# A change to a kernel

A Trainium2 kernel in raw Bass. Each change is traced through the code before it is run; then its result is given, and at the end why.

## The inputs

The reference program's inputs, by name, type and shape:

~~~text
x: float32 [1250, 512]
src: int32 [41250]
dst: int32 [41250]
edge_attr_512: float32 [41250, 512]
L0_gnn_virt_h: float32 [1, 512]
L0_gnn_virt_edge_index: int32 [2, 1]
L0_gnn_Wq: float32 [512, 512]
L0_gnn_Wk: float32 [512, 512]
L0_gnn_Wv: float32 [512, 512]
L0_gnn_bn_gamma: float32 [512]
L0_gnn_bn_beta: float32 [512]
L0_mix_w_qkv: float32 [512, 1536]
L0_mix_w_out: float32 [512, 512]
L0_mix_b_out: float32 [512]
L0_ffn_gate_w: float32 [8, 512]
L0_ffn_w1: float32 [8, 512, 128]
L0_ffn_b1: float32 [8, 128]
L0_ffn_w2: float32 [8, 128, 512]
L0_ffn_b2: float32 [8, 512]
L0_ffn_sw1: float32 [512, 512]
L0_ffn_sb1: float32 [512]
L0_ffn_sw2: float32 [512, 512]
L0_ffn_sb2: float32 [512]
L1_gnn_Wm: float32 [512, 512]
L1_gnn_bm: float32 [512]
L1_gnn_Wu: float32 [512, 1024]
L1_gnn_bu: float32 [512]
L1_gnn_gamma: float32 [512]
L1_gnn_beta: float32 [512]
L1_mix_qkv_w: float32 [1536, 512]
L1_mix_qkv_b: float32 [1536]
L1_mix_out_w: float32 [512, 512]
L1_mix_out_b: float32 [512]
L1_mix_ln_gamma: float32 [512]
L1_mix_ln_beta: float32 [512]
L1_ffn_attn_w: float32 [512, 1]
L1_ffn_attn_b: float32 [1]
L1_ffn_gate_w: float32 [512, 8]
L1_ffn_gate_b: float32 [8]
L1_ffn_w1: float32 [8, 512, 256]
L1_ffn_b1: float32 [8, 256]
L1_ffn_w2: float32 [8, 256, 512]
L1_ffn_b2: float32 [8, 512]
~~~

## The kernel

This version passes the check below. Parts that the changes do not touch are left out, as marked.

~~~python
import concourse.bass as bass
from concourse import mybir
from contextlib import ExitStack
import numpy as np
F32 = mybir.dt.float32
F32R = mybir.dt.float32r
BF16 = mybir.dt.bfloat16
FP16 = mybir.dt.float16
I32 = mybir.dt.int32
U32 = mybir.dt.uint32
U16 = mybir.dt.uint16
ALU = mybir.AluOpType
ACT = mybir.ActivationFunctionType
AX = mybir.AxisListType
ds = bass.ds
N = 1250
D = 512
E = 41250
H = 8
DH = D // H
P = 125
NT = N // P
NP = NT // 2
KT = D // 128
EC = 128
GC = 6
# ... lines 27 to 33 stand in the diff
        self.nc, self.ctx = nc, ctx
        self.banks = ctx.enter_context(nc.psum_tensor("banks", [128, 8, 512], F32))
        self.sems = []
    def sem(self, name):
        self.sems.append(self.nc.alloc_semaphore(name=name))
        return self.sems[-1]
    def clear(self):
        self.nc.clear_and_free_semaphores(self.sems)
        self.nc.all_engine_barrier()
# ... lines 43 to 284 stand in the diff
        for dram, hi, lo in pieces:
            rows = min(max(1, STAGE // hi.shape[-1]), hi.shape[1])
            self.pieces += [((dram, r, rows), hi[:, r:r + rows], lo[:, r:r + rows])
                            for r in range(0, hi.shape[1], rows)] if len(hi.shape) == 3 else [((dram, 0, 0), hi, lo)]
        self.stage = sb(f"{name}_stage", [128, stages, STAGE], F32)
        self.s_in = [k.sem(f"s_{name}_w_in{b}") for b in range(stages)]
        self.s_hi = k.sem(f"s_{name}_w_hi")
        self.s_lo = k.sem(f"s_{name}_w_lo")
    def view(self, n):
        hi = self.pieces[n][1]
        rows, size = hi.shape[0], hi.free_size()
        flat = self.stage[:rows, n % self.stages, 0:size]
        return flat if len(hi.shape) == 2 else flat.rearrange("p (a b) -> p a b", b=hi.shape[-1])
    def load(self, sp, *chosen, first=0, last=None):
        for n, ((dram, r, rows), _, _) in list(enumerate(self.pieces))[first:last]:
            if n >= self.stages:
                sp.wait_ge(self.s_lo, n - self.stages + 1)
# ... lines 302 to 306 left out
    def high(self, act):
        for n, (_, hi, _) in enumerate(self.pieces):
            act.wait_ge(self.s_in[n % self.stages], 16 * (n // self.stages + 1))
            act.copy(hi, self.view(n)).then_inc(self.s_hi, 1)
    def low(self, dve):
        for n, (_, hi, lo) in enumerate(self.pieces):
            dve.wait_ge(self.s_hi, n + 1)
            dve.tensor_tensor(lo, self.view(n), hi.bitcast(F32), ALU.subtract).then_inc(self.s_lo, 1)
    def split(self, pool):
        for n, (_, hi, lo) in enumerate(self.pieces):
            pool.wait_ge(self.s_in[n % self.stages], 16 * (n // self.stages + 1))
            pool.tensor_copy(hi, self.view(n)).then_inc(self.s_hi, 1)
            pool.wait_ge(self.s_hi, n + 1)
            pool.tensor_tensor(lo, self.view(n), hi.bitcast(F32), ALU.subtract).then_inc(self.s_lo, 1)
    def wait(self, pe, pieces=None):
        pe.wait_ge(self.s_lo, pieces or len(self.pieces))
def product(pe, out, lhs, rhs, at, terms, first=True, last=True):
    n = 0
    for term in terms:
        for a, b in ((0, 0), (0, 1), (1, 0)):
            l, r = at(lhs[a], rhs[b], term)
            n += 1
            ins = pe.matmul(out, l, r, start=first and n == 1, stop=last and n == 3 * len(terms))
    return ins
class Normed:
    def __init__(self, k, sb, name, x, mean, rstd, ident, bank, affine=None):
        self.k, self.x, self.mean, self.rstd, self.ident, self.bank = k, x, mean, rstd, ident, bank
        self.affine = affine
        self.xn = sb(f"{name}_xn", [P, 2, D], F32)
        self.hi = sb(f"{name}_hi", [128, KT, 2, P], F32R)
        self.lo = sb(f"{name}_lo", [128, KT, 2, P], F32R)
# ... lines 338 to 340 left out
        self.s_hi = k.sem(f"s_{name}_hi")
        self.s_lo = k.sem(f"s_{name}_lo")
# ... lines 343 to 368 left out
    def high(self, act, i, used=None, value=0, step=0, halves=(0, 1)):
        for h in halves:
            act.wait_ge(self.s_xt, 2 * i + h + 1)
            if used is not None:
                act.wait_ge(used, value + step * h)
            act.copy(self.hi[:, :, h, :], self.psum(h)).then_inc(self.s_hi, 1)
    def low(self, dve, i):
        for h in range(2):
            dve.wait_ge(self.s_xt, 2 * i + h + 1)
            dve.wait_ge(self.s_hi, 2 * i + h + 1)
            dve.tensor_tensor(self.lo[:, :, h, :], self.psum(h), self.hi[:, :, h, :].bitcast(F32),
                              ALU.subtract).then_inc(self.s_lo, 1)
    def wait(self, pe, i):
        pe.wait_ge(self.s_lo, 2 * i + 2)
# ... lines 383 to 386 left out
def chain(eng, sem, start=0):
    n = [start]
    def link(ins):
        n[0] += 1
        ins.then_inc(sem, 1)
        eng.wait_ge(sem, n[0])
    return link
class Stats:
    def __init__(self, k, sb, name, x, mean, rstd, again=None):
        self.x, self.mean, self.rstd, self.again = x, mean, rstd, again
        self.stats = sb(f"{name}_stats", [P, NT, k.nc.vector.BN_STATS_DIM], F32)
        self.mv = sb(f"{name}_mv", [P, NT, 2], F32)
        self.var = sb(f"{name}_var", [P, 2, NT], F32)
        self.s_bn = k.sem(f"s_{name}_bn")
# ... lines 401 to 403 left out
    def tile(self, dve, t, landed=None):
        if landed is not None:
            dve.wait_ge(landed, t * 16 + 16)
        dve.bn_stats(flat(self.stats, t), flat(self.x, t)).then_inc(self.s_bn, 1)
# ... lines 408 to 410 left out
    def finish(self, dve):
        mean, rstd, again, mv, var = self.mean, self.rstd, self.again, self.mv, self.var
        dve.wait_ge(self.s_bn, NT)
        for t in range(NT):
            dve.bn_aggr(mv[:, t, :], self.stats[:, t, :]).then_inc(self.s_ag, 1)
        dve.wait_ge(self.s_ag, NT)
        link = chain(dve, self.s_st)
# ... lines 418 to 428 left out
    def root(self, act):
        act.wait_ge(self.s_st, 2)
        act.activation(self.var[:, 1, :], self.var[:, 0, :], ACT.Sqrt).then_inc(self.s_sq, 1)
        if self.again is not None:
            act.wait_ge(self.s_st, 6)
            act.activation(self.var[:, 1, :], self.var[:, 0, :], ACT.Sqrt).then_inc(self.s_sq, 1)
def attention_phase(k, x, y, mean, rstd, counts, counts_d, ident, Wq, Wk, Wv):
    nc = k.nc
    banks = k.banks
    with ExitStack() as ctx:
        def sb(name, shape, dt):
            return ctx.enter_context(nc.sbuf_tensor(name, shape, dt))
# ... lines 441 to 443 left out
        with ExitStack() as inner:
# ... lines 445 to 464 left out
            def _(sp):
                w.load(sp)
                late.load(sp)
                sp.dma_start(counts_d.rearrange("t p a d -> p t a d"), counts[:, :, :, :]).then_inc(s_stc, 16)
                sp.wait_ge(s_stc, 16)
            @block.gpsimd
            def _(pool):
                pool.memset(vs[:, :, :, DH:DH + 1], 1.0).then_inc(s_one, 1)
                late.split(pool)
            @block.tensor
            def _(pe):
                xt.transposes(pe, 0)
                w.wait(pe, len(w.pieces) // 2)
                with pe.Fori(0, NP) as i:
                    xt.wait(pe, i)
                    xt.transposes(pe, i + 1)
                    for a in range(4):
                        pe.wait_ge(s_kl, 4 * i + a + 1)
                        product(pe, banks[:, 2 + a % 2, 0:2 * P], wk, xt.parts(), feature_tile(a),
                                range(KT)).then_inc(s_kp, 1)
                    w.wait(pe)
                    for h in range(2):
                        pe.wait_ge(s_vc, 2 * i + h + 1)
                        ins = product(pe, banks[:P, 4 + h, :], xt.parts(), wv, half_of(h), range(KT))
                        ins.then_inc(s_vp, 1)
# ... lines 490 to 533 left out
        on = sb("on", [P, 2, D // 2], F32)
# ... lines 535 to 548 left out
        block = ctx.enter_context(nc.Block())
# ... lines 550 to 644 left out
        def _(dve):
# ... lines 646 to 655 left out
            def divide(i, q):
                dve.wait_ge(s_ot, H * i + HG * (q + 1))
                out = banks[:P, 0:2, 0:HG * (DH + 1)].rearrange("p g (h d) -> p g h d", d=DH + 1)
                first = 6 * (2 * i + q)
# ... lines 660 to 681 left out
            with dve.Fori(0, NP) as i:
                clip(i, 0)
                for n in range(NU):
# ... lines 685 to 689 left out
                    cnt = counts[:, ds(2 * i, 2), 2 * u:2 * u + 2, :].rearrange("p g j d -> p j g d")
# ... lines 691 to 708 left out
def mix_phase(k, name, x, y, mean, rstd, ident, mask_in, head_cols, head_rows, wqkv, qkv_b, q_cols, wout, out_b, affine=None, base=None,
              norm=None):
    nc, banks = k.nc, k.banks
    with ExitStack() as ctx:
        def sb(nm, shape, dt):
            return ctx.enter_context(nc.sbuf_tensor(f"{name}_{nm}", shape, dt))
        def sem(nm):
            return k.sem(f"s_{name}_{nm}")
# ... lines 717 to 726 left out
        with ExitStack() as inner:
# ... lines 728 to 739 left out
            stats = Stats(k, sbi, f"{name}s", x, base[0], base[1], again=rstd) if base else None
# ... lines 741 to 757 left out
            s_one, s_f, s_w, s_wh = sem("one"), sem("f"), sem("w"), sem("wh")
# ... lines 759 to 792 left out
            def _(pool):
                pool.memset(ones[:, :], 1.0).then_inc(s_one, 1)
                late.split(pool)
                if norm:
                    pool.sem_inc(s_ba, 1)
                    pool.memset(sums_sq[:, :], 0.0).then_inc(s_ba, 1)
                    with pool.Fori(0, NP) as i:
                        for h in range(2):
                            pool.wait_ge(s_ba, 2 * i + h + 2)
                            pool.wait_ge(s_bs, 2 * i + h + 1)
                            pool.tensor_tensor(sums_sq[:, :], sums_sq[:, :], sq[:, h, :], ALU.add).then_inc(s_ba, 1)
            @block.tensor
            def _(pe):
# ... lines 806 to 828 left out
                def sums(i):
                    for h in range(2):
                        pe.wait_ge(s_kl, 2 * i + h + 1)
                        pe.wait_ge(s_vl, 2 * i + h + 3)
                        for j in range(KT):
                            c = slice(128 * j, 128 * (j + 1))
                            for a, b in ((vh, kh), (vh, kl), (vl, kh)):
                                pe.matmul(banks[:, 6, c], a[:, h, c], b[:, h, c], start=False, stop=False,
                                          skip_group_check=True)
# ... lines 838 to 856 left out
            def _(act):
# ... lines 858 to 861 left out
                with act.Fori(0, NP) as i:
                    for h in range(2):
                        if bias:
                            act.wait_ge(s_kb, 2 * i + h + 1)
                            src = kb[:, h, :]
                        else:
                            act.wait_ge(s_kp, 2 * i + h + 1)
                            src = banks[:P, 2 + h, :]
# ... lines 870 to 973 left out
        block = ctx.enter_context(nc.Block())
        def tile(a, t):
            return a[:, ds(t, 1), :].rearrange("p a f -> p (a f)")
# ... lines 977 to 1117 left out
def flat(a, t):
    return a[:, ds(t, 1), :].rearrange("p a f -> p (a f)")
def plain(a, b, c):
    return a[:, c, :], b[:, c, :]
def experts_phase(k, x, mean, rstd, ident, sel, gate_w, w1, sw1, w2, sw2, b1_cols, b2_rows):
    nc, banks = k.nc, k.banks
    EX, FT = 8, 12
    with ExitStack() as ctx:
        def sb(nm, shape, dt):
            return ctx.enter_context(nc.sbuf_tensor(f"moe_{nm}", shape, dt))
        def sem(nm):
            return k.sem(f"s_moe_{nm}")
        v1 = [sb(f"v1{a}", [128, KT, 1024], F32R) for a in range(2)]
# ... lines 1131 to 1145 left out
        stats = Stats(k, sb, "st1", x, mean, rstd)
# ... lines 1147 to 1159 left out
        s_ct = sem("ct")
# ... lines 1161 to 1168 left out
        block = ctx.enter_context(nc.Block())
# ... lines 1170 to 1172 left out
        def _(sp):
            sp.dma_start(b1[:, :], b1_cols).then_inc(s_bl, 16)
            sp.dma_start(hp[0:EX, :, :].rearrange("p a b -> p (a b)"), sel[:, 0:4 * P]).then_inc(s_bl, 16)
            sp.dma_start(hr[0:EX, :, :].rearrange("p a b -> p (a b)"), sel[:, 4 * P:8 * P]).then_inc(s_bl, 16)
            sp.dma_start(g1[0:EX, 0:2, :, :].rearrange("p a b c -> p (a b c)")[:, 0:EX * 128 - 8 * P],
                         sel[:, 8 * P:EX * 128]).then_inc(s_bl, 16)
            w.load(sp)
            late.load(sp)
        @block.gpsimd
        def _(pool):
            pool.iota(iota8[:, :], [[1, EX]], base=0, channel_multiplier=0,
                      allow_small_or_imprecise_dtypes=True).then_inc(s_c0, 1)
            late.split(pool)
# ... lines 1186 to 1273 left out
                def link(ins):
                    n[0] += 1
                    ins.then_inc(s_gs, 1)
                    dve.wait_ge(s_gs, LINKS * i + n[0])
# ... lines 1278 to 1327 left out
def graph_phase(k, x, y, mean, rstd, ident, deg, counts_d, esum_d, wm, wu, bias_rows, gamma, beta):
    nc, banks = k.nc, k.banks
    with ExitStack() as ctx:
        def sb(nm, shape, dt):
            return ctx.enter_context(nc.sbuf_tensor(f"gn_{nm}", shape, dt))
        def sem(nm):
            return k.sem(f"s_gn_{nm}")
# ... lines 1335 to 1348 left out
        at = [sb(f"at{a}", [128, KT, 2, P], F32R) for a in range(2)]
# ... lines 1350 to 1353 left out
        stats = sb("stats", [P, NT, nc.vector.BN_STATS_DIM], F32)
# ... lines 1355 to 1364 left out
        s_at = sem("at")
# ... lines 1366 to 1373 left out
        block = ctx.enter_context(nc.Block())
# ... lines 1375 to 1400 left out
        def _(pool):
            late.split(pool)
            pool.wait_ge(s_row, 32)
            with pool.Fori(0, NT) as t:
                pool.tensor_tensor(flat(y, t), flat(y, t), row[:, 1, :], ALU.add).then_inc(s_yb, 1)
        @block.tensor
        def _(pe):
# ... lines 1408 to 1424 left out
            with pe.Fori(0, NP) as i:
# ... lines 1426 to 1448 left out
                for h in range(2):
                    out = banks[:P, 4 + h, :]
                    product(pe, out, xt.parts(), wus, half_of(h), range(KT), last=False)
                    product(pe, out, mt, wus, lambda a, b, c: (a[:, c, h, :], b[:, KT + c, :]), range(KT), first=False,
                            last=False)
# ... lines 1454 to 1491 left out
        def _(dve):
# ... lines 1493 to 1565 left out
            for t in range(NT):
                dve.bn_aggr(mv[:, t, :], stats[:, t, :]).then_inc(s_bs, 1)
# ... lines 1568 to 1584 left out
def pooled_phase(k, x, mean, rstd, ident, attn_w, attn_b, gate_w, gate_b, w1, b1_cols, w2, b2, out):
    nc, banks = k.nc, k.banks
    EX, HT, TOP = 8, 2, 2
    with ExitStack() as ctx:
        def sb(nm, shape, dt):
            return ctx.enter_context(nc.sbuf_tensor(f"po_{nm}", shape, dt))
        def sem(nm):
            return k.sem(f"s_po_{nm}")
# ... lines 1593 to 1595 left out
        with ExitStack() as inner:
# ... lines 1597 to 1615 left out
            stats = Stats(k, sbi, "st3", x, mean, rstd)
            s_in, s_c, s_x, s_m, s_w, s_s = sem("in"), sem("c"), sem("x"), sem("m"), sem("w"), sem("s")
            s_pa, s_se = sem("pa"), sem("se")
            s_all, s_e, s_pl, s_gl, s_ge, s_gb = sem("all"), sem("e"), sem("pl"), sem("gl"), sem("ge"), sem("gb")
            block = inner.enter_context(nc.Block())
            @block.sync
            def _(sp):
                sp.dma_start(aw[:, :], attn_w.partition_broadcast(P)).then_inc(s_in, 16)
                sp.dma_start(ab[:, :], attn_b.partition_broadcast(P)).then_inc(s_in, 16)
                sp.dma_start(gw[:, :, :], gate_w.rearrange("(c p) e -> p c e", p=128)).then_inc(s_in, 16)
                sp.dma_start(gb[:, :], gate_b.partition_broadcast(1)).then_inc(s_in, 16)
            @block.gpsimd
            def _(pool):
                pool.memset(ones[:, :], 1.0)
                pool.iota(iota8[:, :], [[1, EX]], base=0, channel_multiplier=0,
                          allow_small_or_imprecise_dtypes=True).then_inc(s_c, 1)
                pool.wait_ge(s_in, 64)
                for t in range(NT):
                    pool.wait_ge(s_x, t + 1)
                    if t >= 2:
                        pool.wait_ge(s_w, t - 1)
                    pool.tensor_tensor(xw[:, t % 2, :], xa[:, t, :], aw[:, :], ALU.mult).then_inc(s_m, 1)
                pool.wait_ge(s_s, 4)
                pool.partition_all_reduce(glob[:, :], top[:, 0:1], 128, bass.bass_isa.ReduceOp.max).then_inc(s_all, 1)
            @block.vector
            def _(dve):
# ... lines 1642 to 1644 left out
                for t in range(NT + 2):
                    if t < NT:
                        dve.tensor_scalar(xa[:, t, :], x[:, t, :], mean[:, t:t + 1], rstd[:, t:t + 1], ALU.subtract,
                                          ALU.mult).then_inc(s_x, 1)
                    if t >= 2:
                        dve.wait_ge(s_m, t - 1)
                        dve.tensor_reduce(sc[:, 0, t - 2:t - 1], xw[:, t % 2, :], AX.X, ALU.add).then_inc(s_w, 1)
# ... lines 1652 to 1658 left out
                dve.wait_ge(s_all, 1)
                link(dve.tensor_scalar(top[:, 1:2], glob[:, :], -1.0, None, ALU.mult))
                dve.wait_ge(s_e, 1)
                dve.tensor_reduce(esum[:, :], sc[:, 1, :], AX.X, ALU.add).then_inc(s_se, 1)
# ... lines 1663 to 1679 left out
                for j, seen in ((0, r1[:, 3]), (1, r1[:, 4])):
                    best, least = r0[:, 3 + j:4 + j], r0[:, 5:6]
# ... lines 1682 to 1697 left out
            def _(act):
                stats.root(act)
                act.wait_ge(s_s, 5)
                act.activation(sc[:, 1, :], sc[:, 0, :], ACT.Exp, bias=top[:P, 1:2]).then_inc(s_e, 1)
                act.wait_ge(s_s, 10)
                act.activation(r1[:, 2], r1[:, 1], ACT.Exp).then_inc(s_ge, 1)
            @block.tensor
            def _(pe):
                pe.wait_ge(s_c, 1)
                pe.wait_ge(s_e, 1)
                pe.wait_ge(s_pa, NT)
                for c in range(KT):
                    pe.matmul(banks[:, 0, c:c + 1], acc[:, c * 128:(c + 1) * 128], ones[:, 0:1], start=True, stop=True)
                pe.wait_ge(s_se, 1)
                pe.matmul(banks[:, 1, 0:1], ones[:, :], esum[:, :], start=True, stop=True).then_inc(s_pl, 1)
                pe.wait_ge(s_s, 7)
                for c in range(KT):
                    ins = pe.matmul(banks[0:1, 2, 0:EX], pl[:, c:c + 1], gw[:, c, :], start=c == 0, stop=c == KT - 1)
                ins.then_inc(s_gl, 1)
                pe.wait_ge(s_gb, 1)
                pe.matmul(banks[:P, 3, 0:TOP], ones[0:1, 0:P], gn[:, :], start=True, stop=True).then_inc(s_gb, 1)
        FT = TOP * HT
        v1 = [sb(f"v1{a}", [128, KT, FT * 128], F32R) for a in range(2)]
# ... lines 1721 to 1739 left out
        s_b1, s_one = sem("b1"), sem("one")
# ... lines 1741 to 1747 left out
        block = ctx.enter_context(nc.Block())
        @block.sync
        def _(sp):
            e = [sp.value_load(chosen[0:1, j:j + 1], min_val=0, max_val=EX - 1) for j in range(TOP)]
            for j in range(TOP):
                sp.dma_start(b1[:, j * HT:(j + 1) * HT], b1_cols[ds(e[j], 1)].rearrange("a p f -> (a p) f"))\
                  .then_inc(s_b1, 16)
            w.load(sp, e)
            with sp.Fori(0, NT) as t:
                sp.wait_ge(s_y, TOP * t + TOP + 2)
                sp.dma_start(out[ds(t * P, P), :], flat(x, t)).then_inc(s_out, 16)
            sp.wait_ge(s_out, NT * 16)
# ... lines 1760 to 1782 left out
        def _(act):
# ... lines 1784 to 1787 left out
            with act.Fori(0, NP) as i:
                for f in range(FT):
# ... lines 1790 to 1794 left out
                    act.copy(ht[0][:, f, :, :].rearrange("p h n -> p (h n)"), hf[:, f % 2, :]).then_inc(s_hh, 1)
# ... lines 1796 to 1801 left out
        def _(dve):
# ... lines 1803 to 1808 left out
            with dve.Fori(0, NP) as i:
                xt.rows(dve, i + 1)
                for f in range(FT):
                    dve.wait_ge(s_hh, FT * i + f + 1)
                    dve.tensor_tensor(ht[1][:, f, :, :].rearrange("p h n -> p (h n)"), hf[:, f % 2, :],
                                      ht[0][:, f, :, :].bitcast(F32).rearrange("p h n -> p (h n)"),
                                      ALU.subtract).then_inc(s_hl, 1)
                xt.low(dve, i + 1)
                for n in range(2 * TOP):
# ... lines 1818 to 1822 left out
                    dve.scalar_tensor_tensor(flat(x, t), eo[:, n % 2, :], gcol[:, j:j + 1], flat(x, t), ALU.mult,
                                             ALU.add).then_inc(s_y, 1)
def graph_transformer(nc, x_in, src, dst, edge_attr, ident_in, mask_in, head_cols, head_rows, sel_in, mean_in,
                      wq, wk, wv, bn_gamma, bn_beta, mix0_wqkv, mix0_wout, mix0_bout,
                      f0_gate, f0_w1, f0_sw1, f0_w2, f0_sw2, f0_b1, f0_b2,
                      gn_wm, gn_wu, gn_bias, gn_gamma, gn_beta,
                      mix1_wqkv, mix1_b, mix1_bq, mix1_wout, mix1_bout, mix1_gamma, mix1_beta,
                      f1_attn_w, f1_attn_b, f1_gate_w, f1_gate_b, f1_w1, f1_b1, f1_w2, f1_b2, out):
    counts_d = nc.dram_tensor("edge_counts", [NT, P, NT, P], U16).ap()
    esum_d = nc.dram_tensor("edge_sums", [NT, P, D], F32).ap()
    with ExitStack() as ctx:
        k = Kernel(nc, ctx)
        ident = k.keep("ident", [128, 128], F32)
        mean = k.keep("mean", [P, NT], F32)
# ... lines 1837 to 1843 stand in the diff
            with ExitStack() as inner:
                def sb(name, shape, dt):
# ... lines 1846 to 1857 stand in the diff
                      norm=(mean_in, bn_gamma, bn_beta))
            x, y = y, x
            experts_phase(k, x, mean, rstd, ident, sel_in, f0_gate, f0_w1, f0_sw1, f0_w2, f0_sw2, f0_b1, f0_b2)
            k.clear()
            mix_phase(k, "mix1", x, y, mean, again, ident, mask_in, head_cols, head_rows, mix1_wqkv, mix1_b, mix1_bq, mix1_wout, mix1_bout,
                      affine=(mix1_gamma, mix1_beta), base=(mean, rstd))
            graph_phase(k, x, y, mean, rstd, ident, deg, counts_d, esum_d, gn_wm, gn_wu, gn_bias, gn_gamma, gn_beta)
            pooled_phase(k, y, mean, rstd, ident, f1_attn_w, f1_attn_b, f1_gate_w, f1_gate_b, f1_w1, f1_b1, f1_w2, f1_b2, out)
def lay_out(i):
    def swap(name, *axes):
        return i[name].transpose(*axes) if axes else i[name].T
    def edges(name, pad):
        a = np.pad(i[name], (0, G * GE - E), constant_values=pad)
        return a.reshape(G * GC, EC).T
    bm, bu = i["L1_gnn_bm"], i["L1_gnn_bu"]
    zero = np.zeros_like(bm)
    return {
        "x": i["x"],
        "src": edges("src", 4095),
        "dst": edges("dst", N),
        "edge_attr": np.pad(i["edge_attr_512"], ((0, G * GE - E), (0, 0))),
# ... lines 1879 to 1883 left out
        "mean_of_nodes": np.full((128, 128), 1.0 / N, np.float32),
# ... lines 1885 to 1915 left out
~~~

## The check

Each version is built for the chip and then run in the instruction-level simulator with its race detector on. The run must end, and the outputs must be finite and agree with the reference within bounds. A version can fail by a data race, a semaphore race, a deadlock, NaN or inf, wrong values, a read of memory that it has not written, or a refusal by the build. The simulator fills memory that was never written with NaN and refuses most reads of bytes that still belong to an earlier tile.

## Change 1, to the kernel above

~~~diff
--- before.py
+++ after.py
@@ -27,7 +27,9 @@
 GE = GC * EC
 G = -(-E // GE)
 STAGE = 2 * D
-POOL_LO = (0, 1, 3, 4)
+CH = G * GC
+UP = 3
+WIN = 64
 EPS = 1e-5
 class Kernel:
     def __init__(self, nc, ctx):
@@ -43,242 +45,230 @@
         self.sems = []
     def keep(self, name, shape, dt):
         return self.ctx.enter_context(self.nc.sbuf_tensor(name, shape, dt))
-def edge_phase(k, src, dst, edge_attr, counts, esum_d, deg, ident, x_in, x, stats):
+def edge_phase(k, src, dst, edge_attr, counts, esum_d, deg, ident, ident_in, x_in, x, stats):
     nc = k.nc
     ctx = ExitStack()
     with ctx:
         def sb(name, shape, dt):
             return ctx.enter_context(nc.sbuf_tensor(name, shape, dt))
         SW = 418
-        idx_i = sb("idx_i", [128, 2, G * GC], I32)
-        dst_f = sb("dst_f", [128, G * GC], F32)
-        src_f = sb("src_f", [128, G * GC], F32)
-        gext = sb("gext", [128, 2, G], F32)
-        gall = sb("gall", [128, 2, G], F32)
-        tcol = sb("tcol", [1, 2, NT, G], F32)
-        gnum = sb("gnum", [1, 2, NT, G], F32)
-        tmask = sb("tmask", [1, 3, NT, G], F32)
-        tlim = sb("tlim", [1, 6, NT], F32)
-        tab = sb("tab", [1, 3, NT], I32)
+        NS = 2 * UP
+        CP = CH // 3
+        W2 = 2 * NT
+        SHIFT = 16 * CH
+        wins = ((0, WIN), (WIN, P))
+        idx_i = sb("idx_i", [128, 2, CH], I32)
+        dst_f = sb("dst_f", [128, 2 * CH], F32)
+        src_f = sb("src_f", [128, 2 * CH], F32)
+        cext = sb("cext", [CP, 2, 3], F32)
+        wlim = sb("wlim", [CP, 2, W2, 3], F32)
+        cnum = sb("cnum", [CP, 2, W2, 3], F32)
+        wmask = sb("wmask", [CP, 3, W2, 3], F32)
+        wext = sb("wext", [CP, 2 * W2], F32)
+        wcol = sb("wcol", [2 * W2, 1], F32)
+        span = sb("span", [1, 8, NT, 2], F32)
+        ni = sb("ni", [1, 2, NT], I32)
+        nf = sb("nf", [1, 6, NT], F32)
+        tab = sb("tab", [1, 4, NT], I32)
         iota_s = sb("iota_s", [128, 3 * SW], FP16)
-        iota_t = sb("iota_t", [128, NT, P + 1], FP16)
-        raw = sb("raw", [128, GC, D], F32)
-        e_hi = sb("e_hi", [128, GC, D], F32R)
-        e_lo = sb("e_lo", [128, GC, D], F32R)
-        oh_s = sb("oh_s", [128, GC, 3 * SW], BF16)
-        oh_d = sb("oh_d", [128, GC, P + 1], F32R)
+        raw = sb("raw", [128, NS, D], F32)
+        oh_s = sb("oh_s", [128, NS, 3 * SW], BF16)
+        oh_d = sb("oh_d", [128, NS, WIN], F32)
         oh_db = oh_d[:, :, :].bitcast(BF16).rearrange("p c (n two) -> p c n two", two=2)[:, :, :, 1]
-        zero_b = sb("zero_b", [128, D], BF16)
-        ct = sb("ct", [128, 3 * SW], F32)
-        es = sb("es", [P, D], F32)
-        s_idx = k.sem("s_idx")
+        ct = sb("ct", [P, 3 * SW], F32)
+        es = sb("es", [P, 2, D], F32)
+        s_const = k.sem("s_const")
+        s_dstin = k.sem("s_dstin")
+        s_srcin = k.sem("s_srcin")
         s_iota = k.sem("s_iota")
         s_big = k.sem("s_big")
+        s_dst = k.sem("s_dst")
+        s_rows = k.sem("s_rows")
         s_prep = k.sem("s_prep")
-        s_all = k.sem("s_all")
+        s_wt = k.sem("s_wt")
         s_tab = k.sem("s_tab")
-        s_raw = [k.sem(f"s_raw{c}") for c in range(GC)]
-        s_hi = [k.sem(f"s_hi{c}") for c in range(GC)]
-        s_lo = [k.sem(f"s_lo{c}") for c in range(GC)]
-        s_oh = [k.sem(f"s_oh{c}") for c in range(GC)]
-        s_use = [k.sem(f"s_use{c}") for c in range(GC)]
+        s_raw = [k.sem(f"s_raw{c}") for c in range(NS)]
+        s_oh = [k.sem(f"s_oh{c}") for c in range(NS)]
+        s_use = [k.sem(f"s_use{c}") for c in range(NS)]
         s_fin = k.sem("s_fin")
         s_ct = k.sem("s_ct")
         s_es = k.sem("s_es")
-        s_ste = k.sem("s_ste")
+        s_ste = [k.sem(f"s_ste{b}") for b in range(2)]
         s_x = k.sem("s_x")
-        s_xu = k.sem("s_xu")
         s_tr = k.sem("s_tr")
         s_tre = k.sem("s_tre")
         banks = k.banks
         block = ctx.enter_context(nc.Block())
         edge_h = edge_attr.rearrange("(c p) f -> c p f", p=EC)
         def visits(eng, t):
-            v0 = eng.value_load(tab[0:1, 0, ds(t, 1)], min_val=0, max_val=NT * G)
-            v1 = eng.value_load(tab[0:1, 1, ds(t, 1)], min_val=1, max_val=NT * G)
+            v0 = eng.value_load(tab[0:1, 0, t:t + 1], min_val=0, max_val=NT * CH)
+            v1 = eng.value_load(tab[0:1, 1, t:t + 1], min_val=1, max_val=NT * CH)
             return v0, v1
+        def first_chunks(eng, t):
+            return [eng.value_load(tab[0:1, 2 + w, t:t + 1], min_val=0, max_val=2 * SHIFT) for w in range(2)]
         @block.sync
         def _(sp):
-            sp.dma_start(idx_i[:, 0, :], src).then_inc(s_idx, 16)
-            sp.dma_start(idx_i[:, 1, :], dst).then_inc(s_idx, 16)
+            sp.dma_start(idx_i[:, 1, :], dst).then_inc(s_dstin, 16)
+            sp.dma_start(idx_i[:, 0, :], src).then_inc(s_srcin, 16)
             sp.wait_ge(s_tab, 1)
-            with sp.Fori(0, NT) as t:
+            for t in range(NT):
                 v0, v1 = visits(sp, t)
-                shift = sp.value_load(tab[0:1, 2, ds(t, 1)], min_val=0, max_val=2 * NT * G)
+                at = first_chunks(sp, t)
                 with sp.Fori(v0, v1) as v:
-                    g = sp.snap(nc.s_assert_within(v + shift - NT * G, 0, G - 1))
-                    for c in range(GC):
-                        sp.wait_ge(s_lo[c], v + 1)
-                        sp.dma_start(raw[:, c, :], edge_h[ds(GC * g + c, 1), :, :].rearrange("a p f -> (a p) f"))\
-                          .then_inc(s_raw[c], 16)
-            sp.wait_ge(s_ste, NT * 16 + 16)
-            sp.wait_ge(s_x, NT * 16 + 16)
+                    for j in range(UP):
+                        for w in range(2):
+                            c = 2 * j + w
+                            n = sp.snap(UP * v + at[w] + (j - SHIFT))
+                            g = sp.snap(nc.s_assert_within(n - (n > CH - 1) * (n - (CH - 1)), 0, CH - 1))
+                            sp.wait_ge(s_use[c], v + 1)
+                            sp.dma_start(raw[:, c, :], edge_h[ds(g, 1), :, :].rearrange("a p f -> (a p) f"))\
+                              .then_inc(s_raw[c], 16)
+            for b in range(2):
+                sp.wait_ge(s_ste[b], NP * 16)
         @block.gpsimd
         def _(pool):
-            pool.iota(tcol[:, 0, :, :], [[P, NT], [0, G]], base=0, channel_multiplier=0,
+            pool.iota(wlim[:, 0, :, :].rearrange("p (t w) c -> p t w c", w=2), [[P, NT], [WIN, 2], [0, 3]], base=0,
+                      channel_multiplier=0, allow_small_or_imprecise_dtypes=True)
+            pool.iota(wlim[:, 1, :, :].rearrange("p (t w) c -> p t w c", w=2), [[P, NT], [P - WIN, 2], [0, 3]],
+                      base=WIN, channel_multiplier=0, allow_small_or_imprecise_dtypes=True)
+            pool.iota(cnum[:, 0, :, :], [[0, W2], [-CP, 3]], base=CH, channel_multiplier=-1,
                       allow_small_or_imprecise_dtypes=True)
-            pool.iota(tcol[:, 1, :, :], [[P, NT], [0, G]], base=P, channel_multiplier=0,
-                      allow_small_or_imprecise_dtypes=True)
-            pool.iota(gnum[:, 0, :, :], [[0, NT], [1, G]], base=1, channel_multiplier=0,
-                      allow_small_or_imprecise_dtypes=True)
-            pool.iota(gnum[:, 1, :, :], [[0, NT], [-1, G]], base=G, channel_multiplier=0,
+            pool.iota(cnum[:, 1, :, :], [[0, W2], [CP, 3]], base=1, channel_multiplier=1,
                       allow_small_or_imprecise_dtypes=True).then_inc(s_iota, 1)
-            pool.wait_ge(s_prep, 5)
-            pool.partition_all_reduce(gall[:, :, :].rearrange("p a g -> p (a g)"),
-                                      gext[:, :, :].rearrange("p a g -> p (a g)"), 128,
-                                      bass.bass_isa.ReduceOp.max).then_inc(s_all, 1)
             pool.iota(iota_s[:, :], [[1, 3 * SW]], base=0, channel_multiplier=0,
-                      allow_small_or_imprecise_dtypes=True)
-            pool.iota(iota_t[:, :, :], [[P, NT], [1, P + 1]], base=0, channel_multiplier=0,
                       allow_small_or_imprecise_dtypes=True).then_inc(s_big, 1)
-            for c in POOL_LO:
-                pool.sem_inc(s_lo[c], 1)
-            pool.wait_ge(s_tab, 1)
-            with pool.Fori(0, NT) as t:
-                v0, v1 = visits(pool, t)
-                with pool.Fori(v0, v1) as v:
-                    for c in POOL_LO:
-                        pool.wait_ge(s_hi[c], v + 1)
-                        pool.wait_ge(s_use[c], v + 1)
-                        pool.tensor_tensor(e_lo[:, c, :], raw[:, c, :], e_hi[:, c, :].bitcast(F32),
-                                           ALU.subtract).then_inc(s_lo[c], 1)
-        @block.scalar
-        def _(act):
-            def rows_of(t):
-                act.dma_start(flat(x, t), x_in[ds(t * P, P), :]).then_inc(s_x, 16)
-            rows_of(0)
-            act.sem_inc(s_es, 1)
-            act.sem_inc(s_ste, 16)
-            act.sem_inc(s_ct, 1)
-            act.wait_ge(s_tab, 1)
-            with act.Fori(0, NT) as t:
-                v0, v1 = visits(act, t)
-                with act.Fori(v0, v1) as v:
-                    for c in range(GC):
-                        act.wait_ge(s_raw[c], v * 16 + 16)
-                        act.wait_ge(s_use[c], v + 1)
-                        act.copy(e_hi[:, c, :], raw[:, c, :]).then_inc(s_hi[c], 1)
-                act.wait_ge(s_fin, t + 1)
-                act.wait_ge(s_tr, t + 1)
-                act.copy(ct[:P, :].rearrange("p (b f) -> p b f", b=3), banks[:P, 0:3, 0:SW]).then_inc(s_ct, 1)
-                act.wait_ge(s_ste, t * 16 + 16)
-                act.copy(es[:, :], banks[:P, 3, :]).then_inc(s_es, 1)
-                act.wait_ge(s_ct, t + 2)
-                act.copy(deg[:, ds(t, 1)], ct[:P, N:N + 1])
-                act.wait_ge(s_xu, t + 1)
-                rows_of(act.snap(nc.s_assert_within((t + 1) % NT, 0, NT - 1)))
-                act.wait_ge(s_es, t + 2)
-                act.dma_start(esum_d[ds(t, 1), :, :].rearrange("t p f -> (t p) f"),
-                              es[:, :]).then_inc(s_ste, 16)
-            stats.root(act)
         @block.vector
         def _(dve):
-            dve.wait_ge(s_idx, 32)
-            dve.tensor_copy(src_f[:, :], idx_i[:, 0, :]).then_inc(s_prep, 1)
-            dve.tensor_copy(dst_f[:, :], idx_i[:, 1, :]).then_inc(s_prep, 1)
-            def counts_out(t):
-                dve.tensor_copy(counts[:, ds(t, 1), 0:8, :].rearrange("p t (b a) f -> p (t b) (a f)", b=2),
-                                banks[:P, 4:6, 0:4 * P])
-                dve.tensor_copy(counts[:, ds(t, 1), 8:NT, :].rearrange("p t a f -> p (t a f)"),
-                                banks[:P, 6, 0:2 * P]).then_inc(s_tre, 1)
-            dve.memset(banks[:, 4:7, :], 0.0)
-            dve.memset(oh_s[:, :, N:], 1.0)
-            dve.memset(zero_b[:, :], 0.0).then_inc(s_prep, 1)
-            dve.wait_ge(s_prep, 3)
-            dg = dst_f[:, :].rearrange("p (g c) -> p g c", c=GC)
-            dve.tensor_reduce(gext[:, 0, :], dg, AX.X, ALU.max).then_inc(s_prep, 1)
-            dve.tensor_reduce(gext[:, 1, :], dg, AX.X, ALU.min, negate=True).then_inc(s_prep, 1)
-            dve.wait_ge(s_all, 1)
+            dve.memset(dst_f[:, CH:], float(N)).then_inc(s_dst, 1)
+            dve.memset(src_f[:, CH:], 4095.0).then_inc(s_dst, 1)
+            dve.memset(oh_s[:, :, N:], 1.0).then_inc(s_dst, 1)
+            dve.wait_ge(s_dstin, 16)
+            dve.tensor_copy(dst_f[:, 0:CH], idx_i[:, 1, :]).then_inc(s_dst, 1)
+            dve.wait_ge(s_srcin, 16)
+            dve.tensor_copy(src_f[:, 0:CH], idx_i[:, 0, :]).then_inc(s_dst, 1)
+            link = chain(dve, s_prep)
+            dve.wait_ge(s_rows, 1)
+            dst_rows = banks[:CP, 7, 0:3 * EC].rearrange("p (c e) -> p c e", e=EC)
+            link(dve.tensor_reduce(cext[:, 0, :], dst_rows, AX.X, ALU.max))
+            link(dve.tensor_reduce(cext[:, 1, :], dst_rows, AX.X, ALU.min))
             dve.wait_ge(s_iota, 1)
-            step = [5]
-            def link(ins):
-                step[0] += 1
-                ins.then_inc(s_prep, 1)
-                dve.wait_ge(s_prep, step[0])
-            gmax = gall[0:1, 0:1, :].to_broadcast([1, NT, G])
-            gmin = gall[0:1, 1:2, :].to_broadcast([1, NT, G])
-            link(dve.tensor_tensor(tmask[:, 0], gmax, tcol[:, 0], ALU.is_ge))
-            link(dve.scalar_tensor_tensor(tmask[:, 1], gmin, -1.0, tcol[:, 1], ALU.mult, ALU.is_lt))
-            link(dve.tensor_tensor(tmask[:, 2], tmask[:, 0], tmask[:, 1], ALU.mult))
-            link(dve.tensor_tensor(tmask[:, 0], tmask[:, 2], gnum[:, 0], ALU.mult))
-            link(dve.tensor_tensor(tmask[:, 1], tmask[:, 2], gnum[:, 1], ALU.mult))
-            hi, lo, cnt, one, v1, v0 = (tlim[:, i, :] for i in range(6))
-            link(dve.tensor_reduce(hi, tmask[:, 0], AX.X, ALU.max))
-            link(dve.tensor_reduce(lo, tmask[:, 1], AX.X, ALU.max))
-            link(dve.tensor_scalar(lo, lo, -1.0, float(G), ALU.mult, ALU.add))
-            link(dve.tensor_scalar(lo, lo, float(G - 1), None, ALU.min))
-            link(dve.tensor_tensor(cnt, hi, lo, ALU.subtract))
-            link(dve.tensor_scalar(cnt, cnt, 1.0, None, ALU.max))
-            link(dve.memset(one, 1.0))
-            link(dve.tensor_tensor_scan(v1, one, cnt, 0.0, ALU.mult, ALU.add))
-            link(dve.tensor_tensor(v0, v1, cnt, ALU.subtract))
-            link(dve.tensor_tensor(lo, lo, v0, ALU.subtract))
-            link(dve.tensor_copy(tab[:, 0, :], v0))
-            link(dve.tensor_copy(tab[:, 1, :], v1))
-            link(dve.tensor_scalar(tab[:, 2, :], lo, float(NT * G), None, ALU.add))
-            for c in range(GC):
-                if c not in POOL_LO:
-                    dve.sem_inc(s_lo[c], 1)
+            most = cext[:, 0:1, :].to_broadcast([CP, W2, 3])
+            least = cext[:, 1:2, :].to_broadcast([CP, W2, 3])
+            link(dve.tensor_tensor(wmask[:, 0], most, wlim[:, 0], ALU.is_ge))
+            link(dve.tensor_tensor(wmask[:, 1], least, wlim[:, 1], ALU.is_lt))
+            link(dve.tensor_tensor(wmask[:, 2], wmask[:, 0], wmask[:, 1], ALU.mult))
+            link(dve.tensor_tensor(wmask[:, 0], wmask[:, 2], cnum[:, 0], ALU.mult))
+            link(dve.tensor_tensor(wmask[:, 1], wmask[:, 2], cnum[:, 1], ALU.mult))
+            link(dve.tensor_reduce(wext[:, :], wmask[:, 0:2, :, :].rearrange("p a w c -> p (a w) c"), AX.X, ALU.max))
+            dve.wait_ge(s_wt, 1)
+            link(dve.tensor_reduce(wcol[:, :], banks[0:2 * W2, 6, 0:CP], AX.X, ALU.max))
+            dve.wait_ge(s_wt, 2)
+            ends = banks[0:1, 6, 128:128 + 2 * W2].rearrange("p (a t w) -> p a t w", a=2, w=2)
+            link(dve.tensor_scalar(span[:, 0], ends[:, 0], -1.0, float(CH), ALU.mult, ALU.add))
+            link(dve.tensor_tensor(span[:, 1], ends[:, 1], span[:, 0], ALU.subtract))
+            link(dve.tensor_reduce(nf[:, 0, :], span[:, 1], AX.X, ALU.max))
+            link(dve.tensor_scalar(nf[:, 1, :], nf[:, 0, :], 3.0 * UP, float(UP - 1), ALU.max, ALU.add))
+            link(dve.tensor_scalar(ni[:, 0, :], nf[:, 1, :], 171.0, None, ALU.mult))
+            link(dve.tensor_scalar(ni[:, 1, :], ni[:, 0, :], 9, None, ALU.arith_shift_right))
+            link(dve.tensor_copy(nf[:, 2, :], ni[:, 1, :]))
+            link(dve.memset(nf[:, 3, :], 1.0))
+            link(dve.tensor_tensor_scan(nf[:, 4, :], nf[:, 3, :], nf[:, 2, :], 0.0, ALU.mult, ALU.add))
+            link(dve.tensor_tensor(nf[:, 5, :], nf[:, 4, :], nf[:, 2, :], ALU.subtract))
+            link(dve.tensor_copy(tab[:, 0, :], nf[:, 5, :]))
+            link(dve.tensor_copy(tab[:, 1, :], nf[:, 4, :]))
+            for w in range(2):
+                link(dve.scalar_tensor_tensor(span[:, 2 + w, :, 0], nf[:, 5, :], -float(UP), span[:, 0, :, w],
+                                              ALU.mult, ALU.add))
+                link(dve.tensor_scalar(tab[:, 2 + w, :], span[:, 2 + w, :, 0], float(SHIFT), None, ALU.add))
             dve.sem_inc(s_tab, 1)
             dve.wait_ge(s_big, 1)
-            with dve.Fori(0, NT) as t:
+            dve.wait_ge(s_dst, 5)
+            for t in range(NT):
                 v0, v1 = visits(dve, t)
-                shift = dve.value_load(tab[0:1, 2, ds(t, 1)], min_val=0, max_val=2 * NT * G)
+                at = first_chunks(dve, t)
                 with dve.Fori(v0, v1) as v:
-                    g = dve.snap(nc.s_assert_within(v + shift - NT * G, 0, G - 1))
-                    for c in range(GC):
-                        chunk = ds(g * GC + c, 1)
-                        dve.wait_ge(s_use[c], v + 1)
-                        dve.tensor_scalar(oh_s[:, c, 0:N], iota_s[:, 0:N], src_f[:, chunk], None, ALU.is_equal)
-                        tile_nodes = iota_t[:, ds(t, 1), :].rearrange("p a f -> p (a f)")
-                        dve.tensor_scalar(oh_d[:, c, :], tile_nodes, dst_f[:, chunk], None,
-                                          ALU.is_equal).then_inc(s_oh[c], 1)
-                        if c not in POOL_LO:
-                            dve.wait_ge(s_hi[c], v + 1)
-                            dve.tensor_tensor(e_lo[:, c, :], raw[:, c, :], e_hi[:, c, :].bitcast(F32),
-                                              ALU.subtract).then_inc(s_lo[c], 1)
+                    for j in range(UP):
+                        for w, (lo, hi) in enumerate(wins):
+                            c = 2 * j + w
+                            g = dve.snap(nc.s_assert_within(UP * v + at[w] + (j - SHIFT), 0, 2 * CH - 1))
+                            dve.wait_ge(s_use[c], v + 1)
+                            dve.tensor_scalar(oh_d[:, c, 0:hi - lo], iota_s[:, t * P + lo:t * P + hi],
+                                              dst_f[:, ds(g, 1)], None, ALU.is_equal)
+                            dve.tensor_scalar(oh_s[:, c, 0:N], iota_s[:, 0:N], src_f[:, ds(g, 1)], None,
+                                              ALU.is_equal).then_inc(s_oh[c], 1)
                 stats.tile(dve, t, s_x)
-                dve.wait_ge(stats.s_bn, t + 1)
-                dve.sem_inc(s_xu, 1)
-                dve.wait_ge(s_tr, t + 1)
-                counts_out(dve.snap(nc.s_assert_within((t + NT - 1) % NT, 0, NT - 1)))
-            dve.wait_ge(s_tr, NT + 1)
-            dve.wait_ge(s_tre, NT)
-            counts_out(NT - 1)
             stats.finish(dve)
         @block.tensor
         def _(pe):
-            for c in range(GC):
+            pe.wait_ge(s_const, 16)
+            pe.wait_ge(s_dst, 4)
+            for c in range(3):
+                ins = pe.transpose(banks[:CP, 7, c * EC:(c + 1) * EC], dst_f[:, c * CP:(c + 1) * CP], ident[:, :])
+            ins.then_inc(s_rows, 1)
+            pe.wait_ge(s_prep, 8)
+            pe.transpose(banks[0:2 * W2, 6, 0:CP], wext[:, :], ident[:CP, :CP]).then_inc(s_wt, 1)
+            pe.wait_ge(s_prep, 9)
+            pe.transpose(banks[0:1, 6, 128:128 + 2 * W2], wcol[:, :], ident[:2 * W2, :2 * W2]).then_inc(s_wt, 1)
+            for c in range(NS):
                 pe.sem_inc(s_use[c], 1)
-            pe.sem_inc(s_tr, 1)
             pe.wait_ge(s_tab, 1)
-            with pe.Fori(0, NT) as t:
+            def visit(v, s, first, last):
+                for j in range(UP):
+                    start, stop = first and j == 0, last and j == UP - 1
+                    for w in range(2):
+                        pe.wait_ge(s_oh[2 * j + w], v + 1)
+                    for b in range(3):
+                        for w, (lo, hi) in enumerate(wins):
+                            pe.matmul(banks[lo:hi, 4 * s + b, 0:SW], oh_db[:, 2 * j + w, 0:hi - lo],
+                                      oh_s[:, 2 * j + w, b * SW:(b + 1) * SW], start=start, stop=stop, skip_group_check=True)
+                    for w in range(2):
+                        pe.wait_ge(s_raw[2 * j + w], v * 16 + 16)
+                    for w, (lo, hi) in enumerate(wins):
+                        ins = pe.matmul(banks[lo:hi, 4 * s + 3, :], oh_d[:, 2 * j + w, 0:hi - lo], raw[:, 2 * j + w, :],
+                                        start=start, stop=stop, skip_group_check=True)
+                        ins.then_inc(s_fin if stop and w else s_use[2 * j + w], 1)
+            def counts_back(t):
+                pe.wait_ge(s_ct, t + 1)
+                for a in range(NT):
+                    ins = pe.transpose(banks[:P, 4 * (t % 2) + a // 4, a % 4 * P:(a % 4 + 1) * P],
+                                       ct[:, a * P:(a + 1) * P], ident[:P, :P])
+                ins.then_inc(s_tr, 1)
+            for t in range(NT):
                 v0, v1 = visits(pe, t)
-                pe.wait_ge(s_ct, t + 1)
-                pe.wait_ge(s_es, t + 1)
-                for b in range(3):
-                    pe.matmul(banks[:P, b, 0:SW], zero_b[:, 0:P], zero_b[:, 0:SW], start=True, stop=False)
-                pe.matmul(banks[:P, 3, :], zero_b[:, 0:P], zero_b[:, :], start=True, stop=False)
-                with pe.Fori(v0, v1) as v:
-                    for c in range(GC):
-                        pe.wait_ge(s_oh[c], v + 1)
-                        for b in range(3):
-                            pe.matmul(banks[:P, b, 0:SW], oh_db[:, c, 0:P], oh_s[:, c, b * SW:(b + 1) * SW],
-                                      start=False, stop=False)
-                        pe.wait_ge(s_hi[c], v + 1)
-                        pe.matmul(banks[:P, 3, :], oh_d[:, c, 0:P], e_hi[:, c, :], start=False, stop=False)
-                        pe.wait_ge(s_lo[c], v + 2)
-                        pe.matmul(banks[:P, 3, :], oh_d[:, c, 0:P], e_lo[:, c, :], start=False,
-                                  stop=False).then_inc(s_use[c], 1)
-                for b in range(3):
-                    pe.matmul(banks[:P, b, 0:SW], zero_b[:, 0:P], zero_b[:, 0:SW], start=False, stop=True)
-                pe.matmul(banks[:P, 3, :], zero_b[:, 0:P], zero_b[:, :], start=False, stop=True).then_inc(s_fin, 1)
-                pe.wait_ge(s_ct, t + 2)
-                pe.wait_ge(s_tre, t + 1)
-                for a in range(NT):
-                    last = pe.transpose(banks[:P, 4 + a // 4, a % 4 * P:(a % 4 + 1) * P], ct[:P, a * P:(a + 1) * P],
-                                        ident[:P, :P])
-                last.then_inc(s_tr, 1)
+                if t >= 2:
+                    pe.wait_ge(s_tre, t - 1)
+                    pe.wait_ge(s_es, t - 1)
+                visit(v0, t % 2, True, False)
+                if t:
+                    counts_back(t - 1)
+                with pe.Fori(v0 + 1, v1 - 1) as v:
+                    visit(v, t % 2, False, False)
+                visit(v1 - 1, t % 2, False, True)
+            counts_back(NT - 1)
+        @block.scalar
+        def _(act):
+            act.dma_start(ident[:, :], ident_in).then_inc(s_const, 16)
+            act.dma_start(x[:, 0, :], x_in[0:P, :]).then_inc(s_x, 16)
+            for t in range(NT):
+                s = t % 2
+                act.wait_ge(s_fin, t + 1)
+                act.sem_inc(s_use[NS - 1], 1)
+                if t >= 2:
+                    act.wait_ge(s_ste[s], t // 2 * 16)
+                act.copy(es[:, s, :], banks[:P, 4 * s + 3, :]).then_inc(s_es, 1)
+                act.copy(ct[:, :].rearrange("p (b f) -> p b f", b=3), banks[:P, 4 * s:4 * s + 3, 0:SW]).then_inc(s_ct, 1)
+                if t + 1 < NT:
+                    act.dma_start(x[:, t + 1, :], x_in[(t + 1) * P:(t + 2) * P, :]).then_inc(s_x, 16)
+                act.wait_ge(s_es, t + 1)
+                act.dma_start(esum_d[t], es[:, s, :]).then_inc(s_ste[s], 16)
+                act.wait_ge(s_ct, t + 1)
+                act.copy(deg[:, t:t + 1], ct[:, N:N + 1])
+                act.wait_ge(s_tr, t + 1)
+                act.copy(counts[:, t, 0:8, :].rearrange("p (b a) f -> p b (a f)", b=2),
+                         banks[:P, 4 * s:4 * s + 2, 0:4 * P])
+                act.copy(counts[:, t, 8:NT, :].rearrange("p a f -> p (a f)"),
+                         banks[:P, 4 * s + 2, 0:2 * P]).then_inc(s_tre, 1)
+            stats.root(act)
 class Weights:
     def __init__(self, k, sb, name, pieces, stages=2):
         self.pieces, self.stages = [], stages
@@ -1837,7 +1827,6 @@
         rstd = k.keep("rstd", [P, NT], F32)
         again = k.keep("again", [P, NT], F32)
         deg = k.keep("deg", [P, NT], F32)
-        s_const = k.sem("s_const")
         with ExitStack() as rows:
             x = rows.enter_context(nc.sbuf_tensor("rows_x", [P, NT, D], F32))
             y = rows.enter_context(nc.sbuf_tensor("rows_y", [P, NT, D], F32))
@@ -1846,12 +1835,7 @@
                     return inner.enter_context(nc.sbuf_tensor(name, shape, dt))
                 counts = sb("counts", [P, NT, NT, P], U16)
                 stats = Stats(k, sb, "st0", x, mean, rstd)
-                with nc.Block() as block:
-                    @block.sync
-                    def _(sp):
-                        sp.dma_start(ident[:, :], ident_in).then_inc(s_const, 16)
-                        sp.wait_ge(s_const, 16)
-                edge_phase(k, src, dst, edge_attr, counts, esum_d, deg, ident, x_in, x, stats)
+                edge_phase(k, src, dst, edge_attr, counts, esum_d, deg, ident, ident_in, x_in, x, stats)
                 attention_phase(k, x, y, mean, rstd, counts, counts_d, ident, wq, wk, wv)
             k.clear()
             mix_phase(k, "mix0", x, y, mean, rstd, ident, mask_in, head_cols, head_rows, mix0_wqkv, None, None, mix0_wout, mix0_bout,
~~~

### Trace

1. The diff, in order.
- Constants: `POOL_LO` goes; `CH = G * GC` = 324, `UP = 3` and `WIN = 64` arrive.
- Buffers: `e_hi`, `e_lo`, `zero_b`, `iota_t` go. `raw`, `oh_s`, `oh_d` have NS = 6 slots, `oh_d` is F32 and 64 wide, and `es` has two slots.
- Semaphores: `s_xu`, `s_lo`, `s_hi` go. `s_dstin`, `s_srcin`, `s_dst`, `s_rows`, `s_wt` arrive, and `s_ste` is split in two.
- Sync: chunk loads are clamped to chunk 323, gated by `s_use[c]`.
- Pool: only iotas.
- Vector: the window table from PSUM banks 6 and 7, then one-hots.
- Tensor: `visit`, `counts_back`, bank sets 0-3 and 4-7.
- Scalar: loads of `ident` and `x`, evacuation of PSUM, `s_use[NS - 1]`.
- Caller: the `ident` block goes and `ident_in` is passed.

2. Table inputs. Is `dst_f` complete when PE transposes it? `pe.wait_ge(s_dst, 4)` covers three memsets and the destination copy, all on the in-order Vector queue. `s_const` covers `ident`. The three transposes give banks[:108, 7, 0:384], read after `s_rows`. Closed.

3. Link counts. Two reductions make 1 and 2, the five mask operations 3 to 7, the `wext` reduction 8; PE waits for 8. The `wcol` reduction makes 9; PE waits for 9 before it writes bank 6 again. Shapes are [108,40] to [40,108], then [40,1] to [1,40]. Bank sharing is closed by these waits.

4. Arithmetic. `cnum[0]` is 324 minus the chunk index, so `span[0]` is the first chunk, 324 if none. `cnum[1]` is index + 1. The window limits are 125t, 125t+64 and 125t+125, matching `wins`. A length of 4 becomes max(4,9)+2 = 11, and 11*171 = 1881, shifted by 9 gives 3 visits. A length of 324 gives 326*171 = 55746, shifted 108, equal to floor(326/3). At least three visits exist, so first, middle and last are distinct.

5. Index bounds. With first chunk 324 and 108 visits the last index is 324 + 323 = 647 = 2*CH - 1, inside `dst_f`. The tail holds 1250.0, which matches no column 0..1249. The DMA clamps to 323 and multiplies finite rows by zero. `v0` stays at or below 1080, so `SHIFT` 5184 - 3240 keeps `at` positive. FP16 represents 0..1253 exactly. Values close.

6. Slots. `s_use[c]` starts at 1; visit v waits for v+1 and its matmul raises it to v+2. For slot 5 at a tile's last visit, `ins.then_inc(s_fin if stop and w else s_use[...])` diverts the increment and `act.sem_inc(s_use[NS - 1], 1)` supplies it after `s_fin`. Can PE's next increment overtake ACT's? It needs `s_oh[5]` and `s_raw[5]` of the next visit, and both producers first wait for ACT's increment. Ordered.

7. PSUM. Windows write partitions 0-63 and 64-124, whole quadrants apart, each with its own `start`. The Trainium skill's PSUM page clears bits per bank and written quadrant, so neither start harms the other. Upper halves of fp32 1.0 are bf16 1.0, so `oh_db` is right. Columns 1250..1253 of `oh_s` are ones from the memset.

8. Tiles. t=0 uses banks 0-3, t=1 banks 4-7, t=2 banks 0-3 after `s_tre` ≥ 1 and `s_es` ≥ 1. `counts_back(0)` runs after the first visit of tile 1 and writes banks 0-2 after `s_ct` ≥ 1, when ACT has copied them. At t=9 `visit` waits for 8 on both, tile 7. The last `counts_back(9)` waits for `s_ct` ≥ 10. Does ACT block PE? ACT waits for `s_tr` only after releasing `s_use[5]`, so the first visit of the next tile can proceed. No cycle.

9. `ct` and `es`. ACT rewrites `ct` only after `s_tr` ≥ t+1. `es` slot 0 at t=2 waits for `s_ste[0]` ≥ 16, at t=4 for 32; slot 1 at t=3 for 16. Each semaphore has one DMA in flight. SP ends on 80 each, five DMAs each. Closed.

10. Removed `s_xu`. Formerly ACT did `act.wait_ge(s_xu, t + 1)` before the next `rows_of`, and DVE raised it after `stats.tile`, itself behind `s_x`. Thus row DMA t had landed before DMA t+1 was issued. Now ACT issues `x[:, 0, :]` with `s_x` +16, and at t=0, after `s_fin` ≥ 1 and two copies, `x[:, 1, :]` with `s_x` +16. Does anything make ACT know that DMA 0 has landed?
- `s_fin` comes from PE, whose inputs, one-hots, `raw`, and `ident` among them, do not depend on `s_x`.
- DVE reaches `dve.wait_ge(landed, 0 * 16 + 16)` only after tile 0's one-hots, and sends nothing to ACT or PE afterwards that would gate DMA 1. `s_oh` of tile 0 was raised before that wait.

11. The consequence. DMA 0 and DMA 1 can be in flight together on one semaphore, and the wait for 16 can be met by, for example, 12 increments of DMA 0 and 4 of DMA 1. The Trainium skill's DMA page says that completion is not FIFO per issuing engine and that two DMAs in flight on one semaphore let an intermediate wait pass early. Do later tiles gain an order? Tile 1's first visit needs DVE past `stats.tile(0)`, so DMA 2, issued after `s_fin` ≥ 2, is ordered after DVE's wait for 16, but not after DMA 1. The same overlap therefore stands at every middle t: DMA t and t+1. Only the wait for 160 at t=9 is a full total.

12. Does the timing save it? DMA 0 is issued at the start and tile 0's work is long, so the values would come out right in a typical run. The order is nevertheless not established, and the waits at 16, 32 up to 144 are intermediate. The new code splits `s_idx` into two semaphores exactly where intermediate waits were needed, and `Weights` keeps one per stage; `s_x` lacks either.

13. Weighing. Table, slots, banks and evacuation close. The clamp expression and register use in the unrolled loops rest on unseen builder behaviour. The standing fault is `s_x`: different DMA increments can meet DVE's wait. It would be reported as a semaphore race at the `s_x` wait, before any wrong value; the remaining doubt is whether the detector treats DMAs of one queue as ordered.

Verdict before the run: it fails with a semaphore race (chance of passing: 35 in 100).

### Result

The version failed with a semaphore race.

~~~text
SemaphoreRace: Activation (I-5331) increments semaphore 137:s_x from 16 to 32 and is not ordered after DVE (I-2180)'s wait for it >= 16, which can be met by Activation (I-5326) (incremented it to 16) and also by this update: on hardware the wait may pass after either.
~~~

## Trying a fix

Steps 10 and 11 found it: I-5326 loads `x[:, 0, :]`, I-5331 loads `x[:, 1, :]`, and I-2180 is DVE's wait for 16. The lost `s_xu` order must return: before issuing row load t+1, Activation waits until load t has landed.

~~~diff
--- before.py
+++ after.py
@@ -259,4 +259,5 @@
                 act.copy(ct[:, :].rearrange("p (b f) -> p b f", b=3), banks[:P, 4 * s:4 * s + 3, 0:SW]).then_inc(s_ct, 1)
                 if t + 1 < NT:
+                    act.wait_ge(s_x, t * 16 + 16)
                     act.dma_start(x[:, t + 1, :], x_in[(t + 1) * P:(t + 2) * P, :]).then_inc(s_x, 16)
                 act.wait_ge(s_es, t + 1)
~~~

Load t+1 now follows all 16 increments of load t, so its own increments are ordered after those that DVE's wait counts. The new wait needs only a load issued one tile earlier and nothing from DVE, so it adds no cycle. `s_ste` and `s_raw` already hold back their next DMA. The remaining risk is a second fault hidden behind this one, in the new window table, clamp or PSUM sharing. Chance of passing: 79 in 100.

The patched version failed with a data race.

~~~text
RaceCondition: Single-core race (core 0)
WRITE(ct) without proper synchronization with prior op READ(ct) which is Activation instruction #7, but this WRITE is only synchronized with Activation instructions through #4.
Prior Instruction I-5336 : ACT TensorCopy wait:S[s_ct]>=1 out=[dt.float32@deg_set:[[10, 125], [1, 1]]] in=[dt.float32@ct_set+1250:[[1254, 125], [1, 1]]] 
Current Instruction I-5343 : ACT TensorCopy out=[dt.float32@ct_set:[[1254, 125], [1, 1254]]] in=[dt.float32@banks_set+2048:[[4096, 125], [512, 3], [1, 418]]]  update:S[s_ct]++1
~~~

### A second try, on top of the first

The race on `s_x` is gone; another fault that it hid now shows. I-5336 is tile 0's `act.copy(deg[:, t:t + 1], ct[:, N:N + 1])`, Activation instruction #7, and I-5343 is tile 1's copy into `ct`. Queue order alone does not satisfy the detector. I-5343's waits prove Activation only through #4, apparently tile 0's `ct` copy, whose `s_ct` was waited on; the degree copy raises nothing. `s_tr` covers PE's reads of `ct` only. Formerly the `e_hi` copies raised `s_hi`, PE waited for it, and `s_fin` carried that back; the change removed them. PE's `s_tre` wait reaches only tile t-2. Activation must wait for an increment behind the degree copy: the second `counts` copy already raises `s_tre`, and a wait there covers every tile.

~~~diff
--- before.py
+++ after.py
@@ -270,4 +270,5 @@
                 act.copy(counts[:, t, 8:NT, :].rearrange("p a f -> p (a f)"),
                          banks[:P, 4 * s + 2, 0:2 * P]).then_inc(s_tre, 1)
+                act.wait_ge(s_tre, t + 1)
             stats.root(act)
 class Weights:
~~~

Each tile raises `s_tre` once, so t+1 is its exact count, and that increment follows the degree copy on Activation's queue. The next `ct` write is then ordered after the read. Activation waits only for its own earlier copy, so no cycle forms, and PE's waits on `s_tre` keep their meaning. Slots in `es`, `raw` and the one-hots have waits for their last readers. A further fault in later tiles or in the values remains possible. Chance of passing: 82 in 100.

The patched version passed the check.

The run confirms both waits together on the printed check; the patched version was not run on a chip. The patch removes the cause of both reports. It gives up two row loads in flight, and the second wait sits earlier than the next `ct` copy, so it also holds back the `s_use[NS - 1]` release and the `es` copy. "The lost `s_xu` order must return" is too strong: with a semaphore of its own for each load, no such order is needed.

## Why change 1 failed

For a wait for at least a count, an uncounted increment is safe if ordered after the wait or after the increments that it counted. The old handshake gave the first order; the new wait on Activation gives the second.

The second fault has its own rule: in this check, issue order on Activation's queue does not show that an earlier copy's read has ended before a later copy's write. Without an explicit drain between the two, a wait must count the increment of that read or of a later compute instruction on its engine. The `e_hi` path through PE gave this before the change. No run shows that a chip would meet this second fault, so its wait may do no more than quiet the check.

A chip is exposed to the first fault too. The Trainium skill's DMA page says that two DMAs in flight on one semaphore can let an intermediate wait pass early. By its rule for k, 125 partitions likely give k = 5, so each load adds 11 at once; 11 + 11 = 22 passes the wait for 16 with no data landed. `bn_stats` would then read stale rows. That overlap needs a load still in flight when the next one is issued: possible, not run.

The trace in hindsight. The verdict was right. Step 10 decided it, by asking what tells Activation that load 0 has landed once `s_xu` is gone; step 11 supplied the rule. Step 9 was wrong to close `ct`: it counted PE's reads through `s_tr` and left out Activation's own read of `ct[:, N:N + 1]` for `deg`. The first run stopped at `s_x`, so that fault showed only in the second. Step 11's "12 increments of DMA 0 and 4 of DMA 1" is only an illustration; with k = 5 each load would add 11 at once. Step 12's "the values would come out right in a typical run" is a guess, not run. The message settles step 13's doubt: one issuing queue did not order the two increments. The patched version keeps the clamp and the unrolled register loads, so step 13's other doubt, on the builder, closes as well.

To carry over. When a change removes a handshake that held back the next DMA on a shared counting semaphore, check for each intermediate wait whether the next increment is still ordered after that wait, or after the increments that it counts; a path through other engines counts only if it starts after one of these. Then check what else the removed signals ordered, an engine's own earlier reads of a reused buffer included.
